# A change to a kernel

A Trainium2 kernel in raw Bass. Each change is traced through the code before it is run; then its result is given, and at the end why.

## The inputs

The reference program's inputs, by name, type and shape:

~~~text
x: float32 [3125, 256]
src: int32 [53125]
dst: int32 [53125]
edge_attr_3: float32 [53125, 3]
edge_type_8: int32 [53125]
L0_gnn_Wl1: float32 [256, 256]
L0_gnn_Wr1: float32 [256, 256]
L0_gnn_att1: float32 [4, 64]
L0_gnn_b1: float32 [256]
L0_gnn_Wl2: float32 [256, 256]
L0_gnn_Wr2: float32 [256, 256]
L0_gnn_att2: float32 [1, 256]
L0_gnn_b2: float32 [256]
L0_ffn_W_fx: float32 [256, 512]
L0_ffn_b_fx: float32 [512]
L0_ffn_W_x: float32 [256, 512]
L0_ffn_b_x: float32 [512]
L0_ffn_W_slice: float32 [64, 64]
L0_ffn_b_slice: float32 [64]
L0_ffn_W_q: float32 [64, 64]
L0_ffn_W_k: float32 [64, 64]
L0_ffn_W_v: float32 [64, 64]
L0_ffn_W_out: float32 [512, 256]
L0_ffn_b_out: float32 [256]
L0_ffn_temperature: float32 [1, 8, 1, 1]
L1_gnn_weight: float32 [8, 256, 256]
L1_gnn_h_bias: float32 [256]
L1_gnn_loop_weight: float32 [256, 256]
L1_ffn_W_gat: float32 [256, 16]
L1_ffn_att_src: float32 [4, 4]
L1_ffn_att_dst: float32 [4, 4]
L1_ffn_b_gat: float32 [16]
L1_ffn_ln_gamma: float32 [16]
L1_ffn_ln_beta: float32 [16]
L1_ffn_W1: float32 [4, 256, 512]
L1_ffn_b1: float32 [4, 512]
L1_ffn_W2: float32 [4, 512, 256]
L1_ffn_b2: float32 [4, 256]
L1_ffn_edge_index: int32 [2, 65536]
L2_gnn_W1: float32 [256, 256]
L2_gnn_b1: float32 [256]
L2_gnn_W2: float32 [256, 256]
L2_gnn_b2: float32 [256]
L2_ffn_router_w: float32 [32, 256]
L2_ffn_router_b: float32 [32]
L2_ffn_W1: float32 [32, 256, 64]
L2_ffn_b1: float32 [32, 64]
L2_ffn_W2: float32 [32, 64, 256]
L2_ffn_b2: float32 [32, 256]
L3_gnn_W: float32 [256, 256]
L3_gnn_a_src: float32 [8, 32]
L3_gnn_a_dst: float32 [8, 32]
L3_gnn_edge_W: float32 [256, 3]
L3_gnn_edge_b: float32 [256]
L3_gnn_bias: float32 [256]
L3_ffn_Wg: float32 [256, 8]
L3_ffn_bg: float32 [8]
L3_ffn_W1: float32 [8, 256, 1024]
L3_ffn_b1: float32 [8, 1024]
L3_ffn_W2: float32 [8, 1024, 256]
L3_ffn_b2: float32 [8, 256]
~~~

## The kernel

This version passes the check below. Parts that the changes do not touch are left out, as marked.

~~~python
from contextlib import ExitStack
import numpy as np
import concourse.bass as bass
from concourse import mybir
F = mybir.dt.float32
BF = mybir.dt.bfloat16
I32 = mybir.dt.int32
U32 = mybir.dt.uint32
U16 = mybir.dt.uint16
ALU = mybir.AluOpType
ACT = mybir.ActivationFunctionType
AX = mybir.AxisListType.X
PE_ENGINE = mybir.EngineType.PE
DVE_ENGINE = mybir.EngineType.DVE
ACT_ENGINE = mybir.EngineType.Activation
N = 3125
NB = 25
D = 256
# ... lines 19 to 24 left out
class Sem:
    def __init__(self, sem, step, first=0):
        self.sem, self.step, self.first = sem, step, first
        self.n = self.base = 0
    def up(self):
        self.n += 1
        return self.step
    def at(self, k):
        assert k > 0
        return self.first + (self.base + k) * self.step
    def now(self):
        return self.first + self.n * self.step
class Ring:
    def __init__(self, nc, name, size):
        self.slots = [Sem(nc.alloc_semaphore(f"{name}{i}"), 16) for i in range(size)]
    def sem(self, t):
        return self.slots[t % len(self.slots)].sem
    def up(self, t):
        return self.slots[t % len(self.slots)].up()
    def at(self, t):
        s = self.slots[t % len(self.slots)]
        return s.at(t // len(self.slots) + 1)
class Kernel:
    def __init__(self, nc):
        self.nc = nc
        self.sems, self.rings, self.names = {}, {}, 0
        self.idle, self.lasting = [], set()
        self.bounds = {}
        self.edges = ExitStack()
        self.sums = nc.alloc_psum_tensor("ps", [128, 8 * 512], F)
        self.ps = [self.sums[:, 512 * i:512 * (i + 1)] for i in range(8)]
    def sem(self, name, step=1, lasting=False):
        if name not in self.sems:
            if self.idle and not lasting:
                old = min(self.idle, key=Sem.now)
# ... lines 60 to 66 stand in the diff
    def ring(self, name, size):
        if name not in self.rings:
            self.rings[name] = Ring(self.nc, name, size)
        return self.rings[name]
    def begin(self):
        self.idle += [s for name, s in self.sems.items() if name not in self.lasting]
        self.sems = {name: s for name, s in self.sems.items() if name in self.lasting}
        for s in self.sems.values():
            s.base = s.n
        for r in self.rings.values():
            for s in r.slots:
                s.base = s.n
    def nm(self, s):
        self.names += 1
        return f"{s}_{self.names}"
    def alloc(self, es):
        def sb(n, shape, dt=F):
            return es.enter_context(self.nc.sbuf_tensor(self.nm(n), shape, dt))
# ... lines 85 to 87 left out
def fence(k):
    nc, met = k.nc, k.sem("fence_met", lasting=True)
    nc.vector.drain().then_inc(met.sem, met.up())
    nc.scalar.drain().then_inc(met.sem, met.up())
    nc.tensor.drain().then_inc(met.sem, met.up())
    nc.sync.drain().then_inc(met.sem, met.up())
    nc.vector.wait_ge(met.sem, met.now())
    nc.scalar.wait_ge(met.sem, met.now())
    nc.tensor.wait_ge(met.sem, met.now())
    nc.sync.wait_ge(met.sem, met.now())
    nc.gpsimd.wait_ge(met.sem, met.now())
def chain(k, op, *args, **kw):
    done = k.sem("vector_step", lasting=True)
    k.nc.vector.wait_ge(done.sem, done.now())
    return op(*args, **kw).then_inc(done.sem, done.up())
def step(k, ins):
    done = k.sem("vector_step", lasting=True)
    return ins.then_inc(done.sem, done.up())
def after_steps(k, engine):
    done = k.sem("vector_step", lasting=True)
    engine.wait_ge(done.sem, done.now())
def bc(ap, shape):
    return ap.to_broadcast(shape)
# ... lines 111 to 114 left out
def mm(k, out, lhsT, rhs, start=True, stop=True):
    return k.nc.tensor.matmul(out, lhsT, rhs, start=start, stop=stop, skip_group_check=True)
# ... lines 117 to 124 left out
    def __init__(self, k, engine, offs, top, least=0):
        self.k, self.engine, self.offs, self.top, self.least = k, engine, offs, top, least
        self.at = None
# ... lines 128 to 135 left out
def constants(k):
    nc = k.nc
    al = nc.alloc_sbuf_tensor
# ... lines 139 to 144 left out
    k.iof = al("iof", [128, 128], F)
# ... lines 146 to 152 left out
        gp = nc.gpsimd
        gp.wait_ge(set_up.sem, set_up.at(2))
        gp.affine_select(out=k.ident[:, :], in_=k.ident[:, :], compare_op=ALU.not_equal, fill=1.0, base=0,
                         pattern=[[-1, 128]], channel_multiplier=1).then_inc(made.sem, made.up())
        gp.affine_select(out=k.ltri[:, :], in_=k.ones[:, :], compare_op=ALU.is_gt, fill=0.0, base=0,
                         pattern=[[1, 128]], channel_multiplier=-1).then_inc(made.sem, made.up())
        gp.affine_select(out=k.lmask[:, :], in_=k.ones[:, :], compare_op=ALU.is_gt, fill=0.0, base=0,
                         pattern=[[-1, 128]], channel_multiplier=1).then_inc(made.sem, made.up())
# ... lines 161 to 166 left out
    def vector():
        vec = nc.vector
        vec.memset(k.ones[:, :], 1.0).then_inc(set_up.sem, set_up.up())
        vec.memset(k.ident[:, :], 0.0).then_inc(set_up.sem, set_up.up())
        vec.wait_ge(made.sem, made.at(6))
        vec.wait_ge(set_up.sem, set_up.at(2))
        vec.tensor_copy(k.ltrib[:, :], k.ltri[:, :])
        vec.tensor_copy(k.onesb[:, :], k.ones[:, :])
        vec.tensor_copy(k.identb[:, :], k.ident[:, :])
        vec.tensor_copy(k.io4[:, :, :], bc(k.iof[:, :].unsqueeze(2), [128, 128, 4]))
# ... lines 177 to 179 left out
class Graph:
    def __init__(self, k, name, E, T, TS, bits):
        self.name, self.T, self.bits, self.half = name, T, bits, 64.0 * E
        self.C = (T + 127) // 128
        self.flags = edge_flags_dram(k, name, T, TS)
        self.rows = k.dram(f"dst_rows_{name}", (T * 128,), BF)
        al = k.alloc(k.edges)
        self.st = al(f"st_{name}", [128, 26])
        self.dl = al(f"dl_{name}", [128, T])
        self.src = al(f"src_{name}", [128, T], U32)
        self.blk = al(f"blk_{name}", [128, self.C])
# ... lines 191 to 210 left out
        sb = k.alloc(es)
        self.first = sb("keys", [128, 1, 512])
        self.later = sb("keys", [128, 2, 512])
        self.unsorted = k.dram("unsorted", (128, 2 * 512))
        self.dst = [sb("dst", [128, n]) for n in (416, 512)]
        self.table = k.dram("attr_rows", (128 * 416, 4))
        self.rows = sb("attrs", [128, 416, 4])
# ... lines 218 to 226 left out
        self.blk = [g.blk for g in graphs]
        self.blk128 = [g.blk128 for g in graphs]
        self.window = [g.window for g in graphs]
def make_keys(k, e, a, x, wl):
    nc = k.nc
    vec, act, sp = nc.vector, nc.scalar, nc.sync
    J = 416
    ei = a['L1_ffn_edge_index']
    with ExitStack() as es:
        sb = k.alloc(es)
# ... lines 237 to 239 left out
        at = sb("at", [128, J, 3])
        far, whole, low = sb("far", [128, 512]), sb("whole", [128, 512], I32), sb("low", [128, 512], I32)
        head = sb("head", [128, 512], I32)
        first = sb("first", [128, 3])
# ... lines 244 to 246 left out
        src_put, put = k.sem("sources_put"), k.sem("attrs_put")
# ... lines 248 to 267 left out
        def scalar():
            act.wait_ge(loaded_at.sem, loaded_at.at(len(parts_at)))
            act.copy(e.rows[:, :, 1:4], at[:, :, :]).then_inc(put.sem, put.up())
# ... lines 271 to 281 left out
        def beyond(key, bits, scale, base):
            end = (1 << 30) | (4095 << bits)
# ... lines 284 to 324 left out
class Sorter:
# ... lines 326 to 343 left out
        k, vec = self.k, self.k.nc.vector
# ... lines 345 to 360 left out
    def turned_merges(self, i, at, d):
        k, vec = self.k, self.k.nc.vector
        self.turns.append(at)
        to, steps = [], []
        for g in range(self.NL + 1):
            if g < self.NL:
                vec.wait_ge(self.turned.sem, self.turned.at(self.NL * i + g + 1))
                out, bank = self.pair[1 - at][:, g, :], k.ps[self.banks(i, g)]
# ... lines 369 to 389 left out
        k, vec = self.k, self.k.nc.vector
        ii, bit, sign, turn = self.ii, self.bit, self.sign, self.turn
        at = 0
# ... lines 393 to 414 left out
        at = 1 - at
# ... lines 416 to 435 left out
        self.at = at
class FirstTable:
    def __init__(self, k, es, x, h, xT, wl, table):
        sb = k.alloc(es)
        self.k, self.xT, self.wl, self.table = k, xT, wl, table
# ... lines 441 to 443 left out
        self.sums, self.squares = sb("sums", [128, NB]), sb("squares", [128, NB])
# ... lines 445 to 449 left out
        self.summed, self.meant, self.squared = k.sem("row_sums"), k.sem("row_means"), k.sem("row_squares")
# ... lines 451 to 478 left out
        k, vec = self.k, self.k.nc.vector
# ... lines 480 to 540 left out
def sort_keys(k, e, m, n, rows):
    nc = k.nc
    vec, act, pe = nc.vector, nc.scalar, nc.tensor
    with ExitStack() as es:
        sb = k.alloc(es)
# ... lines 546 to 554 left out
        signed, summed = k.sem("blocks_signed"), k.sem("signs_summed")
# ... lines 556 to 568 left out
        def scalar():
            rows.spreads()
            for i in range(52):
                dst, b = e.dst[i // 26], i % 26
                if i >= 2:
                    act.wait_ge(signed.sem, signed.at(i - 1))
                act.activation(junk[:, i % 2, 0:dst.shape[1]], dst[:, :], ACT.Sign, bias=e.bias[:, b:b + 1],
                               accum_out=e.signs[:, i:i + 1]).then_inc(signed.sem, signed.up())
            rows.scalar()
# ... lines 578 to 582 left out
        def vector():
            vec.memset(zeros[:, :], 0.0).then_inc(zeros_set.sem, zeros_set.up())
            rows.small()
            for _ in sorter.steps(between):
                pass
            e.sorted_keys = sorter.pair[sorter.at]
        def tiles_of(g, j):
            S, st, C = e.starts[:, 26 * j:26 * j + 26], g.st, g.C
# ... lines 591 to 643 left out
    vec, C = k.nc.vector, g.C
# ... lines 645 to 647 left out
        ins = vec.tensor_scalar(dl[:, c, :], hi[:, c, :], g.blk128[:, c:c + 1], None, ALU.subtract)
# ... lines 649 to 653 left out
    chain(k, vec.scalar_tensor_tensor, out=flags[:, :, :], in0=hi[:, 0:C, :], scalar=-FILL, in1=match[:, 0:C, :],
          op0=ALU.add, op1=ALU.mult)
    after_steps(k, vec)
    vec.tensor_scalar(flags[:, :, :], flags[:, :, :], FILL, None, ALU.add).then_inc(flagged.sem, flagged.up())
def place_keys(k, e, m):
    nc = k.nc
    vec, act, pe, gp, sp = nc.vector, nc.scalar, nc.tensor, nc.gpsimd, nc.sync
    C = m.C
    with ExitStack() as es:
        sb = k.alloc(es)
# ... lines 664 to 666 left out
        match, dl, flags, src, typ = (sb(n, [128, C, 128]) for n in ("match", "dl", "flags", "low", "low"))
        dlb = sb("dlb", [128, C, 128], BF)
        stored, fetched = k.sem("keys_stored", 16), k.ring("keys_fetched", 2).slots[0]
        split, put = k.sem("keys_split"), k.sem("rows_rounded")
# ... lines 671 to 687 left out
        def vector():
# ... lines 689 to 697 left out
            vec.scalar_tensor_tensor(out=typ[:, :, :], in0=low[:, :, :], scalar=3200.0, in1=src[:, :, :],
                                     op0=ALU.mult, op1=ALU.add).then_inc(split.sem, split.up())
# ... lines 700 to 702 left out
        def scalar():
            act.wait_ge(split.sem, split.at(1))
            act.copy(dlb[:, :, :], dl[:, :, :]).then_inc(put.sem, put.up())
        def tensor():
            for i, of in enumerate((dl, src, typ)):
                pe.wait_ge(split.sem, split.at(i + 1))
# ... lines 709 to 717 left out
class LaterLists:
    AT = 46
    def __init__(self, k, es):
        self.k, self.m, self.n = k, k.first, k.second
        sb = k.alloc(es)
        self.sorter = Sorter(k, sb, 2, lambda i, g: 6 + g)
        self.sorter.unsorted = sb("keys", [128, 2, 512])
        self.loaded = k.sem("later_keys_loaded", 16, lasting=True)
# ... lines 726 to 729 left out
        self.keys_n, self.keys_m = sb("keys", [128, n.C, 128], I32), sb("keys", [128, m.C, 128], I32)
        self.hi, self.own, self.low = (sb(x, [128, n.C, 128], I32) for x in ("hi", "own", "low"))
        self.match, self.dl, self.flags, self.src = (sb(x, [128, n.C, 128]) for x in ("match", "dl", "flags", "low"))
        self.ids = sb("ids", [128, m.C, 128])
        self.dlb = sb("dlb", [128, n.C, 128], BF)
# ... lines 735 to 738 left out
    def joined(self):
        k = self.k
        self.sorter.turned = k.sem("later_keys_turned")
        self.stored, self.fetched = k.sem("keys_stored", 16), k.ring("keys_fetched", 2).slots[1]
        self.split, self.put = k.sem("keys_split"), k.sem("rows_rounded")
# ... lines 744 to 748 left out
        k, gp = self.k, self.k.nc.gpsimd
# ... lines 750 to 754 left out
    def sync(self):
# ... lines 756 to 758 left out
            sp.dma_start(k.sorted_lists[of][0:512, :].rearrange("(p c) j -> p (c j)", p=128),
                         pair[:, g, :]).then_inc(self.stored.sem, self.stored.up())
        sp.wait_ge(self.put.sem, self.put.at(1))
        store_tiles(k, self.n.rows, self.n, self.dlb, self.lists_stored)
# ... lines 763 to 772 stand in the diff
                told = next(self.work, "sorted")
                if told == "to be turned":
                    self.rounds.setdefault(i, []).append(len(self.sorter.made) - 1)
                    return
                if told == "sorted":
                    self.ended, self.ended_at = self.sorter.done.now(), i
                    assert i <= self.AT - 4, i
                    return
        elif i >= self.AT + 2:
            self.place(i - self.AT - 2)
    def place(self, u):
        k, vec, low = self.k, self.k.nc.vector, self.low
        if u == 0:
            vec.wait_ge(self.fetched.sem, self.fetched.at(self.n.C + self.m.C))
# ... lines 787 to 792 stand in the diff
            vec.wait_ge(self.split.sem, self.split.at(2))
            chain(k, vec.tensor_scalar, low[:, 0:4, :], self.keys_m[:, :, :], 65535, None, ALU.bitwise_and)
            after_steps(k, vec)
            vec.tensor_copy(self.ids[:, :, :], low[:, 0:4, :]).then_inc(self.split.sem, self.split.up())
        if 2 <= u < 5:
            out = (self.n.dl, self.n.src, k.ids)[u - 2]
# ... lines 799 to 804 left out
    def tensor(self, i):
# ... lines 806 to 809 left out
        if 0 <= u < 3:
            of = (self.dl, self.src, self.ids)[u]
            pe.wait_ge(self.split.sem, self.split.at(u + 1))
# ... lines 813 to 817 left out
def gather_attrs(k, n=None):
    gp, ring, cast = k.nc.gpsimd, k.attr_ring, k.attr_cast
    end = k.T if n is None else k.attrs_begun + n
    for t in range(k.attrs_begun, end):
        spot = k.attr_spot[:, t % len(ring.slots):t % len(ring.slots) + 1]
        if t >= len(ring.slots):
            gp.wait_ge(ring.sem(t), ring.slots[t % len(ring.slots)].now())
        gp.tensor_copy(spot, k.ids[:, t:t + 1]).then_inc(cast.sem, cast.up())
        gp.wait_ge(cast.sem, cast.now())
        gather(k, k.attr[:, t, :], k.attr_rows, spot, 53248).then_inc(ring.sem(t), ring.up(t))
    k.attrs_begun = end
def ring_done(k, engine, ring):
    for s in ring.slots:
        if s.n:
            engine.wait_ge(s.sem, s.now())
def tile_blocks(k, T, st, blk, offsets):
    vec, pe = k.nc.vector, k.nc.tensor
    halves = [(0, min(T, 512))] + ([(512, T)] if T > 512 else [])
    with ExitStack() as es:
        sb = k.alloc(es)
        first = sb("first", [24, 24])
# ... lines 839 to 842 left out
        def vector():
            chain(k, vec.tensor_tensor, first[:, :], st[0:24, 1:25], k.ident[0:24, 0:24], ALU.mult)
# ... lines 845 to 849 left out
            for h, (u, v) in enumerate(halves):
                step(k, vec.tensor_copy(blk[:, u:v], k.ps[h][:, 0:v - u]))
            after_steps(k, vec)
            for i, (w, o) in enumerate(offsets):
                vec.tensor_scalar(o, blk[32 * i:32 * i + 1, :], float(w), None, ALU.mult)
# ... lines 855 to 862 left out
def both_graphs(k, a, x):
    m = Graph(k, "m", 53248 // 128, 440, 448, 15)
    n = Graph(k, "n", 512, 536, 544, 12)
    al = k.alloc(k.edges)
# ... lines 867 to 874 stand in the diff
    k.attr_spot = al("attr_spot", [128, 16], U32)
    k.attr_cast = k.sem("attr_index_cast", lasting=True)
    k.attr = al("attr", [128, m.T, 4])
    k.pairs = k.dram("pair_counts", (32 * PAIRS, 1))
    k.pairs_cleared = k.sem("pairs_cleared", 16, lasting=True)
    k.pairs_sent, k.pairs_begun = k.ring("pairs_sent", 8), 0
    k.index_cast = k.sem("pair_index_cast", lasting=True)
# ... lines 882 to 885 left out
    sb = k.alloc(k.layer)
    k.h, k.xT, k.brow = sb("h", [128, NB * D]), sb("xT", [128, 2, 3200]), sb("brow", [128, D])
    k.first_table = k.dram("xl_g1", (3200, D))
    with ExitStack() as es:
# ... lines 890 to 893 left out
        place_keys(k, e, m)
        k.unsorted, k.sorted_lists = e.unsorted, e.sorted
        k.attr_rows, k.attr_ring, k.attrs_begun = e.table, k.ring("attrs_gathered", 16), 0
# ... lines 897 to 903 stand in the diff
    with ExitStack() as es:
        s = k.alloc(es)("sent", [TS - T + 1, 128])
        k.begin()
        cleared, stored = k.sem("edges_cleared"), k.sem("sentinels_stored", 16)
        def vector():
            nc.vector.memset(s[:, :], -7.0).then_inc(cleared.sem, cleared.up())
# ... lines 910 to 920 left out
def to_rows(k, src, C, dram, dt=F):
    nc = k.nc
    with ExitStack() as es:
        buf = k.alloc(es)("rows", [128, 4, 128], dt)
        k.begin()
        turned, kept, stored = k.sem("turned"), k.sem("turn_kept"), k.ring("rows_stored", 4)
# ... lines 927 to 934 left out
        def scalar():
            for a in range(n):
                w = min(128, C - 128 * a)
                nc.scalar.wait_ge(turned.sem, turned.at(a + 1))
                if a >= 4:
                    nc.scalar.wait_ge(stored.sem(a), stored.at(a - 4))
                nc.scalar.copy(buf[0:w, a % 4, :], k.ps[a % 2][0:w, 0:128]).then_inc(kept.sem, kept.up())
# ... lines 942 to 953 left out
def seg_softmax(k, L, H, C, T, flags, M=None):
    nc = k.nc
    vec, act, pe, sp = nc.vector, nc.scalar, nc.tensor, nc.sync
# ... lines 957 to 960 left out
    G = len(spans)
    Lj = L.rearrange("p (q j) -> p j q", j=J)
    Mj = None if M is None else M.rearrange("p (q j) -> p j q", j=J)
    with ExitStack() as es:
        sb = k.alloc(es)
# ... lines 966 to 970 left out
        ends = sb("ends", [128, n])
        first, last = sb("first", [128, n]), begins
# ... lines 973 to 1123 left out
    vec, act, pe = nc.vector, nc.scalar, nc.tensor
# ... lines 1125 to 1128 left out
        sb = k.alloc(es)
# ... lines 1130 to 1229 left out
class Scores:
# ... lines 1231 to 1234 left out
    def place(self, b):
        h = 512 // self.n
        return self.k.ps[4 + b // h][:, self.n * (b % h):self.n * (b % h) + self.n]
# ... lines 1238 to 1243 left out
    def blocks(self, xT, b0, w):
# ... lines 1245 to 1260 left out
class Ahead:
    def __init__(self, k, es):
        self.k, self.sb = k, k.alloc(es)
        self.begun = k.sem("weights_ahead", 16, lasting=True)
# ... lines 1265 to 1272 left out
    def close(self):
        self.upto = self.begun.now()
# ... lines 1275 to 1277 left out
def run_warm(k, bank, n):
    for _ in range(n):
        mm(k, k.ps[bank][:, :], k.ident[:, :], k.tiles[:, 0:512])
def project_rows(k, xT, w, M, projected, taken, at=0):
# ... lines 1282 to 1291 left out
            ins.then_inc(projected.sem, projected.up())
            i += 1
def onehots(k, buf, dl, t):
    return k.nc.vector.tensor_tensor(buf, bc(k.iof[:, :].unsqueeze(1), [128, 4, 128]),
# ... lines 1296 to 1304 stand in the diff
        sb = k.alloc(es)
# ... lines 1306 to 1368 stand in the diff
    nc = k.nc
    vec, act, pe, gp, sp = nc.vector, nc.scalar, nc.tensor, nc.gpsimd, nc.sync
    S, R, RO, V = 4, 6, 4, D + H * (1 if own is None else 2)
    counts = H == 4
    V1 = V + 1 if counts else V
    G = T // S
    with ExitStack() as es:
        sb = k.alloc(es)
        k.begin()
        g = sb("g", [128, R * S, max(V1, W)])
        oh = sb("oh", [128, RO * S, 128])
        acc = sb("acc", [128, NB * 265])
        rden = sb("rden", [128, NB, H])
        top = sb("top", [128, NB, H])
        both = sb("both", [128, 2, NB, H])
        bank, room, ends = sb("bank", [1, T], I32), sb("room", [1, T], U16), sb("ends", [1, NB], U16)
        av = ex.rearrange("p (h t) -> p t h", h=H)
        mv = None if M is None else M.rearrange("p (h t) -> p t h", h=H)
        reloaded, marked_p = k.ring("group_reloaded", 6), k.sem("onehots_made_p")
        marked, weighed = k.sem("onehots_made"), k.sem("rows_weighed")
        tile_summed, emptied = k.sem("tile_summed"), k.sem("bank_emptied")
        listed, ones_set = k.sem("banks_listed"), k.sem("ones_set")
        shifted, powered = k.sem("logits_shifted"), k.sem("numerators_made")
        shares, own_weighed = k.sem("shares_made"), k.sem("own_weighed")
        block_kept = k.sem("block_kept")
        summed_none, emptied_all = tile_summed.now() + 1, emptied.now() + 1
        bank_of = Offsets(k, PE_ENGINE, bank, 7 * 512)
        room_for = Offsets(k, PE_ENGINE, room, emptied_all + 18, emptied_all)
        end_of = Offsets(k, ACT_ENGINE, ends, summed_none + T, summed_none)
        a3 = acc[:, :].rearrange("p (b c) -> p b c", b=NB)
# ... lines 1399 to 1404 left out
        def wait_group(eng, i):
            eng.wait_ge(tile_summed.sem, tile_summed.at(S * i + S + 1))
# ... lines 1407 to 1414 left out
        def lists():
            vec.tensor_scalar(bank[:, :], k.blocks, 7, 9, ALU.bitwise_and,
                              ALU.logical_shift_left).then_inc(listed.sem, listed.up())
            vec.tensor_scalar(room[:, :], k.blocks, float(emptied_all - 7), float(emptied_all), ALU.add,
                              ALU.max).then_inc(listed.sem, listed.up())
            vec.tensor_scalar(ends[:, 0:NB - 1], k.first.st[0:1, 1:NB], float(summed_none), None,
                              ALU.add).then_inc(listed.sem, listed.up())
            vec.memset(ends[:, NB - 1:NB], summed_none + T).then_inc(listed.sem, listed.up())
        def vector():
# ... lines 1424 to 1431 left out
            vec.wait_ge(emptied.sem, emptied.at(NB + 1))
# ... lines 1433 to 1479 left out
        def mark(engine, i, tiles, done):
            if i >= RO:
                wait_group(engine, i - RO)
            for t in range(S * i + tiles.start, S * i + tiles.stop):
                place = oh[:, t % (RO * S), :]
# ... lines 1485 to 1504 left out
        def scalar():
            act.copy(k.sums[:, :], bc(k.iof[:, 0:1], [128, 8 * 512])).then_inc(emptied.sem, emptied.up())
            act.wait_ge(listed.sem, listed.at(4))
            for b in range(NB):
                end = end_of(b)
# ... lines 1510 to 1521 left out
        def tensor():
# ... lines 1523 to 1527 left out
            for i in range(G):
# ... lines 1529 to 1532 left out
                for t in range(S * i, S * i + S):
                    place, room_made = bank_of(t), room_for(t)
# ... lines 1535 to 1543 left out
class DstMarks:
    def __init__(self, k, es, rows, T, done, R=3):
        sb = k.alloc(es)
        self.k, self.rows, self.T, self.done, self.R = k, rows, T, done, R
        self.rowb = sb("rowb", [128, 2, 2048], BF)
        self.oh = sb("ohT", [128, R, 512], BF)
        self.loaded, self.marked = k.ring("dst_rows_loaded", 2), k.sem("dst_marked")
# ... lines 1551 to 1560 left out
    def mark(self, i):
        vec, c = self.k.nc.vector, i // 4
        if i % 4 == 0:
            vec.wait_ge(self.loaded.sem(c), self.loaded.at(c))
        if i >= self.R:
            self.done(vec, i - self.R)
        vec.tensor_scalar(self.oh[:, i % self.R, :], self.rowb[:, c % 2, 512 * (i % 4):512 * (i % 4) + 512],
                          self.k.pidx[:, 0:1], None, ALU.is_equal).then_inc(self.marked.sem, self.marked.up())
# ... lines 1569 to 1572 left out
        sb = k.alloc(es)
# ... lines 1574 to 1582 left out
        self.ends = sb("ends", [128, 3])
# ... lines 1584 to 1597 left out
        k, vec = self.k, self.k.nc.vector
# ... lines 1599 to 1616 left out
        k, vec = self.k, self.k.nc.vector
        part, spot, at = self.part, self.spot, k.pair_at
# ... lines 1619 to 1641 left out
        k, vec = self.k, self.k.nc.vector
# ... lines 1643 to 1651 left out
        chain(k, vec.scalar_tensor_tensor, out=k.pair_count[:, :], in0=self.same[:, :], scalar=self.ends[:, 2:3],
              in1=k.pair_count[:, :], op0=ALU.mult, op1=ALU.add)
def scatter_counts(k, n):
    gp, ring, cast = k.nc.gpsimd, k.pairs_sent, k.index_cast
    S = k.pair_spot.shape[1]
# ... lines 1657 to 1665 left out
def gatv2_logits(k, T, table, xr3, Wr, wr, att_row, att, bias, brow, H, L, kept, sums, h3, own, x):
    nc = k.nc
    vec, act, pe, gp, sp = nc.vector, nc.scalar, nc.tensor, nc.gpsimd, nc.sync
    G, R = T // 4, 4 if H == 4 else 6
    with ExitStack() as es:
        sb = k.alloc(es)
# ... lines 1672 to 1676 left out
        gathered, stored = k.ring("group_gathered", 6).slots, k.ring("group_stored", 6)
        joined, scaled, relued = k.sem("rows_joined"), k.sem("rows_scaled"), k.sem("leaky_made")
        weighed, summed = k.sem("rows_weighed"), k.sem("heads_summed")
        off = Offsets(k, PE_ENGINE, k.off768, 24 * 3 * D)
        marks = DstMarks(k, es, k.m_rows, T, lambda eng, i: eng.wait_ge(joined.sem, joined.at(i + 1)), 5)
        runs = PairCounts(k, es) if H == 4 else None
        ends = DstRows(k, sums, wr, h3, xr3, r[:, 0, :, :])
# ... lines 1684 to 1686 left out
        def bank(t):
            return k.ps[(t // 2) % 8][:, D * (t % 2):D * (t % 2) + D]
# ... lines 1689 to 1739 left out
        def scalar():
            ends.scalar()
            for i in range(G):
                act.wait_ge(joined.sem, joined.at(i + 1))
                if i >= 3:
                    act.wait_ge(summed.sem, summed.at(i - 2))
                for u in range(2):
                    act.activation(half(i, u), rows(i, u), ACT.Copy,
                                   scale=0.2).then_inc(scaled.sem, scaled.up())
# ... lines 1749 to 1813 left out
    vec, sp = nc.vector, nc.sync
    with ExitStack() as es:
        sb = k.alloc(es)
# ... lines 1817 to 1830 left out
        def vector():
            for b in range(NB):
                vec.wait_ge(projected.sem, projected.at(b + 1))
                vec.tensor_copy(h3[:, b, :], k.ps[2 + b % 4][:, 0:D]).then_inc(taken.sem, taken.up())
# ... lines 1835 to 1854 left out
        vec, xT = self.k.nc.vector, self.xT
# ... lines 1856 to 1865 left out
    def scalar(self):
        act = self.k.nc.scalar
        for i in range(NB + 1):
            if i < NB:
                act.wait_ge(self.projected.sem, self.projected.at(i + 1))
                act.copy(self.part(i, 0), self.ps(i)).then_inc(self.part_a.sem, self.part_a.up())
            if i >= 1:
                act.wait_ge(self.taken.sem, self.taken.at(i))
                act.copy(self.part(i - 1, 1), self.rest[:, (i - 1) % 4, :]).then_inc(self.part_a.sem, self.part_a.up())
def gat_layer(k, table, kept, xT, Wr, att, bias, brow, H, acc, x=None):
    T, TS = k.T, k.TS
    with ExitStack() as es:
        sb = k.alloc(es)
# ... lines 1879 to 1890 left out
    pe, vec, act = k.nc.tensor, k.nc.vector, k.nc.scalar
# ... lines 1892 to 1932 left out
    vec, act = nc.vector, nc.scalar
# ... lines 1934 to 1953 left out
        def scalar():
            for b in range(NB):
                act.wait_ge(biased.sem, biased.at(b + 1))
                if b >= 4:
                    act.wait_ge(made.sem, made.at(b - 3))
                act.activation(e[:, b % 4, :], h3[:, b, :], ACT.Exp).then_inc(powered.sem, powered.up())
                kept_a(b)
# ... lines 1961 to 1966 left out
    sb = k.alloc(k.pair_lists)
# ... lines 1968 to 1976 left out
        table = k.dram("xl_g2", (3200, D))
# ... lines 1978 to 1982 left out
    vec, act, pe, sp = nc.vector, nc.scalar, nc.tensor, nc.sync
    with ExitStack() as es:
        sb = k.alloc(es)
# ... lines 1986 to 2002 left out
        rows = xn.rearrange("p (b c) -> p b c", b=NB)
# ... lines 2004 to 2046 left out
        def scalar():
            for i in range(4):
                act.wait_ge(turned.sem, turned.at(i + 1))
                act.copy(wxT[:, i, :], k.ps[i][:, 0:D]).then_inc(turn_kept.sem, turn_kept.up())
            for b in range(NB):
                act.wait_ge(shifted.sem, shifted.at(b + 1))
                for h in range(8):
                    w = sw[:, b, 64 * h:64 * h + 64]
                    ins = act.activation(w, w, ACT.Exp, bias=mx[:, b % 4, h:h + 1], accum_out=total[:, b % 4, h:h + 1])
                ins.then_inc(powered.sem, powered.up())
# ... lines 2057 to 2098 left out
def slice_attention(k, a, Pm, pp):
    nc = k.nc
    vec, act, pe, sp = nc.vector, nc.scalar, nc.tensor, nc.sync
    with ExitStack() as es:
        sb = k.alloc(es)
# ... lines 2104 to 2110 left out
        st = sb("st", [128, 4, D + 1])
# ... lines 2112 to 2118 left out
        at = sb("at", [64, 8, 64])
# ... lines 2120 to 2139 left out
        def bank(b, h):
            return k.ps[b][0:64, 64 * h:64 * h + 64]
# ... lines 2142 to 2222 left out
        def scalar():
            act.wait_ge(shifted.sem, shifted.at(1))
            act.activation(at[:, :, :], at[:, :, :], ACT.Exp).then_inc(powered.sem, powered.up())
# ... lines 2226 to 2232 left out
    vec, act, pe = nc.vector, nc.scalar, nc.tensor
    with ExitStack() as es:
        sb = k.alloc(es)
# ... lines 2236 to 2265 left out
        def scalar():
            for b in range(NB):
                act.wait_ge(turned.sem, turned.at(b + 1))
                if b >= 4:
                    act.wait_ge(applied.sem, applied.at(b - 3))
                act.copy(wT[:, b % 4, :, :].rearrange("p a b -> p (a b)"),
                         k.ps[4 + b % 3][:, :]).then_inc(kept.sem, kept.up())
        def vector():
            vec.wait_ge(loaded.sem, loaded.at(1))
            for b in range(NB):
                vec.wait_ge(applied.sem, applied.at(b + 1))
                vec.tensor_tensor(x3[:, b, :], x3[:, b, :], k.ps[2 + b % 2][:, 0:D],
                                  ALU.add).then_inc(taken.sem, taken.up())
                vec.wait_ge(taken.sem, taken.at(b + 1))
                vec.tensor_tensor(x3[:, b, :], x3[:, b, :], bo[:, :], ALU.add)
# ... lines 2281 to 2286 left out
        sb = k.alloc(es)
# ... lines 2288 to 2298 left out
def relation_tables(k, x, xT, table, later, ahead, w, wl, brow):
    nc = k.nc
    vec, act, sp = nc.vector, nc.scalar, nc.sync
    s = float(np.sqrt(np.float32(0.5)))
    with ExitStack() as es:
        sb = k.alloc(es)
# ... lines 2305 to 2341 left out
        def wait_slot(eng, i):
            if i >= 6:
                eng.wait_ge(stored.sem(i), stored.slots[i % 6].at(2 * (i // 6)))
        def vector():
# ... lines 2346 to 2348 left out
            vec.wait_ge(later.loaded.sem, later.loaded.now())
# ... lines 2350 to 2360 left out
        def scalar():
            for i in range(1, 4 * NB, 2):
                act.wait_ge(projected.sem, projected.at(i + 1))
                wait_slot(act, i)
                act.copy(buf[:, i % 6, :], k.ps[2 + i % 4][:, :]).then_inc(kept_a.sem, kept_a.up())
# ... lines 2366 to 2370 left out
def stage_l1_gnn(k, x, a):
    s = float(np.sqrt(np.float32(0.5)))
    table = k.dram("hx_rel", (8 * 3200, D))
    scatter_counts(k, 120)
    second_lists(k)
    with ExitStack() as es:
        h = k.alloc(es)("h", [128, NB * D])
        with ExitStack() as e1:
            later = LaterLists(k, e1)
            with ExitStack() as e2:
# ... lines 2381 to 2385 left out
                        k.nc.sync.dma_start(w[:, c, D * r:D * (r + 1)], a['L1_gnn_weight'][r, 128 * c:128 * (c + 1), :]
                                            ).then_inc(ahead.begun.sem, ahead.begun.up())
                wl = ahead.matrix("wl", a['L1_gnn_loop_weight'], D)
                brow = ahead.row("brow", a['L1_gnn_h_bias'], D)
# ... lines 2390 to 2396 stand in the diff
def top2_weights(k, mv, dn, w0, w1):
    nc = k.nc
    vec, act = nc.vector, nc.scalar
    subtracted, powered = k.sem("top2_subtracted"), k.sem("top2_powered")
    def vector():
        after_steps(k, vec)
        vec.tensor_tensor(dn[:, :], mv[:, :, 1], mv[:, :, 0], ALU.subtract).then_inc(subtracted.sem, subtracted.up())
        vec.wait_ge(powered.sem, powered.at(1))
        step(k, vec.tensor_scalar(dn[:, :], w1, 1.0, None, ALU.add))
        chain(k, vec.reciprocal, w0, dn[:, :])
        chain(k, vec.tensor_tensor, w1, w1, w0, ALU.mult)
    def scalar():
        act.wait_ge(subtracted.sem, subtracted.at(1))
        act.activation(w1, dn[:, :], ACT.Exp).then_inc(powered.sem, powered.up())
# ... lines 2411 to 2413 left out
    vec = k.nc.vector
# ... lines 2415 to 2421 left out
    vec = k.nc.vector
    with ExitStack() as es:
        sb = k.alloc(es)
# ... lines 2425 to 2432 left out
        def vector():
            top_scores(k, mv, mi, sc)
            chain(k, vec.tensor_copy, mf[:, :, :], mi[:, :, 0:2])
            top2_weights(k, mv, dn, w[:, :, 0], w[:, :, 1])
            chain(k, vec.tensor_tensor, gates, io, bc(mf[:, :, 0:1], [128, NB, E]), ALU.is_equal)
            chain(k, vec.tensor_tensor, gates, gates, bc(w[:, :, 0:1], [128, NB, E]), ALU.mult)
            chain(k, vec.tensor_tensor, t1[:, :, :], io, bc(mf[:, :, 1:2], [128, NB, E]), ALU.is_equal)
            chain(k, vec.tensor_tensor, t1[:, :, :], t1[:, :, :], bc(w[:, :, 1:2], [128, NB, E]), ALU.mult)
            chain(k, vec.tensor_tensor, gates, gates, t1[:, :, :], ALU.add)
# ... lines 2442 to 2444 left out
    T = k.second.T
    k.gate_lists = ExitStack()
    sb = k.alloc(k.gate_lists)
# ... lines 2448 to 2452 left out
def finish_second(k):
# ... lines 2454 to 2457 left out
    with ExitStack() as e2:
        blk = k.alloc(e2)("blk", [128, T])
# ... lines 2460 to 2505 left out
def gate_logits(k, a, T, table, gs, ad3, L, xT, ys):
# ... lines 2507 to 2513 left out
    with ExitStack() as es:
# ... lines 2515 to 2523 left out
        gathered, cut = k.ring("group_gathered", 6).slots, k.sem("values_cut")
# ... lines 2525 to 2528 left out
        off = Offsets(k, PE_ENGINE, k.n12, 24 * 12)
# ... lines 2530 to 2704 left out
def add_experts(k, x, gates, outputs):
# ... lines 2706 to 2710 left out
    added = k.sem("outputs_added")
# ... lines 2712 to 2715 left out
    def vector():
        for b in range(NB):
            outputs.wait(vec, b)
            for e in range(E):
                if e >= 1:
                    vec.wait_ge(added.sem, added.at(E * b + e))
                vec.scalar_tensor_tensor(out=x3[:, b, :], in0=outputs.y[:, b % R, e, :], scalar=gates[:, b, e:e + 1],
                                         in1=x3[:, b, :], op0=ALU.mult, op1=ALU.add).then_inc(added.sem, added.up())
# ... lines 2724 to 2890 left out
        def scalar():
            act.wait_ge(shifted.sem, shifted.at(2))
            act.activation(both[:, :, :, :], both[:, :, :, :], ACT.Exp).then_inc(powered.sem, powered.up())
            act.wait_ge(var_made.sem, var_made.at(1))
            act.activation(mu[:, :], mu[:, :], ACT.Sqrt).then_inc(root_made.sem, root_made.up())
# ... lines 2896 to 2942 left out
    def vector():
        vec.tensor_scalar(dinv[:, :], k.degree[:, :], 1.0, None, ALU.add).then_inc(var_made.sem, var_made.up())
        vec.wait_ge(root_made.sem, root_made.at(1))
        vec.reciprocal(dinv[:, :], dinv[:, :])
    def scalar():
        act.wait_ge(var_made.sem, var_made.at(1))
        act.activation(dinv[:, :], dinv[:, :], ACT.Sqrt).then_inc(root_made.sem, root_made.up())
# ... lines 2950 to 3276 left out
    def vector(self):
        k, vec = self.k, self.k.nc.vector
        vec.wait_ge(self.biases.sem, self.biases.at(6))
        vec.wait_ge(self.cleared.sem, self.cleared.at(1))
        split_biases(k, self.bs, self.bf)
        self.ahead.wait(vec)
        self.all_made(vec)
        for b0, b1, of in self.places():
            step(k, vec.tensor_tensor(self.out[:, b0:b1, :], of, bc(self.bias[:, :].unsqueeze(1), [128, b1 - b0, self.n]),
                                      ALU.add))
# ... lines 3287 to 3484 left out
            def vector():
                k.begin()
                top_scores(k, mv, mi, lg)
                chain(k, nc.vector.tensor_copy, mf[:, :], mi[:, :, 0])
# ... lines 3489 to 3553 left out
        def scalar():
            for b in range(NB + 1):
                if b < NB:
                    act.wait_ge(projected.sem, projected.at(b + 1))
                    act.copy(h3[:, b, 0, :], ps(b)).then_inc(part_a.sem, part_a.up())
                if b >= 1:
                    act.wait_ge(subtracted.sem, subtracted.at(b))
                    act.copy(h3[:, b - 1, 1, :], rest[:, (b - 1) % 4, :]).then_inc(part_a.sem, part_a.up())
# ... lines 3562 to 3921 left out
        def scalar():
            for t in range(T):
                for h in range(2):
                    act.wait_ge(hid.sem, hid.at(2 * t + h + 1))
                    if t >= 2:
                        act.wait_ge(hid_turned.sem, hid_turned.at(2 * (t - 2) + h + 1))
                    act.activation(hb[:, t % 2, 512 * h:512 * (h + 1)], k.ps[1 + 2 * (t % 2) + h][:, :],
                                   ACT.Gelu).then_inc(hid_kept.sem, hid_kept.up())
# ... lines 3930 to 3935 left out
def add_two(k, x3, ys, weight):
    nc = k.nc
    vec, sp = nc.vector, nc.sync
    S, R = 5, 6
# ... lines 3940 to 4021 left out
            def vector():
                k.begin()
                top_scores(k, mv, mi, sc)
                chain(k, nc.vector.tensor_copy, mf[:, :, :], mi[:, :, 0:2].rearrange("p b k -> p k b"))
# ... lines 4026 to 4066 left out
~~~

## The check

Each version is built for the chip and then run in the instruction-level simulator with its race detector on. The run must end, and the outputs must be finite and agree with the reference within bounds. A version can fail by a data race, a semaphore race, a deadlock, NaN or inf, wrong values, a read of memory that it has not written, or a refusal by the build. The simulator fills memory that was never written with NaN and refuses most reads of bytes that still belong to an earlier tile.

## Change 1, to the kernel above

~~~diff
--- before.py
+++ after.py
@@ -60,7 +60,7 @@
                 self.idle.remove(old)
                 self.sems[name] = Sem(old.sem, step, old.now())
             else:
-                self.sems[name] = Sem(self.nc.alloc_semaphore(name), step)
+                self.sems[name] = Sem(self.nc.alloc_semaphore(self.nm(name)), step)
             if lasting:
                 self.lasting.add(name)
         return self.sems[name]
@@ -763,10 +763,6 @@
         sp.wait_ge(self.flagged.sem, self.flagged.at(1))
         store_tiles(k, self.n.flags[128:128 + 128 * self.n.T], self.n, self.flags, self.lists_stored)
         sp.wait_ge(self.lists_stored.sem, self.lists_stored.at(4))
-    def scalar(self):
-        act = self.k.nc.scalar
-        act.wait_ge(self.split.sem, self.split.at(1))
-        act.copy(self.dlb[:, :, :], self.dl[:, :, :]).then_inc(self.put.sem, self.put.up())
     def vector(self, i):
         if self.ended is None:
             for _ in range(3):
@@ -787,6 +783,8 @@
             tile_places(k, self.n, self.keys_n, self.hi, self.own, self.match, self.dl, self.flags, self.split,
                         self.flagged)
         if u == 1:
+            vec.wait_ge(self.split.sem, self.split.at(1))
+            vec.tensor_copy(self.dlb[:, :, :], self.dl[:, :, :]).then_inc(self.put.sem, self.put.up())
             chain(k, vec.tensor_scalar, low[:, :, :], self.keys_n[:, :, :], 4095, None, ALU.bitwise_and)
             after_steps(k, vec)
             vec.tensor_copy(self.src[:, :, :], low[:, :, :]).then_inc(self.split.sem, self.split.up())
@@ -867,8 +865,8 @@
     k.T, k.T2, k.first, k.second = m.T, n.T, m, n
     k.TS, k.TS2 = 448, 544
     k.degree = al("degree", [128, NB])
-    offs = al("offs_m", [97, m.T], I32)
-    k.off256, k.off768, k.off24, k.blocks = (offs[32 * i:32 * i + 1, :] for i in range(4))
+    offs = al("offs_m", [65, m.T], I32)
+    k.off768, k.off24, k.blocks = (offs[32 * i:32 * i + 1, :] for i in range(3))
     k.dlA, k.xsrc = m.dl, m.src
     k.xtyp = al("xtyp", [128, m.T], U32)
     k.ids = al("ids", [128, m.T])
@@ -897,7 +895,7 @@
         k.sorted_edges = e.sorted[0]
     with ExitStack() as es:
         blk = k.alloc(es)("blk_m", [128, m.T])
-        tile_blocks(k, m.T, m.st, blk, ((256, k.off256), (768, k.off768), (24, k.off24), (1, k.blocks)))
+        tile_blocks(k, m.T, m.st, blk, ((768, k.off768), (24, k.off24), (1, k.blocks)))
 def edge_flags_dram(k, name, T, TS):
     nc = k.nc
     d = k.dram(f"dsts_{name}", (128 * (TS + 2),))
@@ -1296,9 +1294,9 @@
                                      bc(dl[:, t:t + 4].unsqueeze(2), [128, 4, 128]), ALU.is_equal)
 def is_kept(t):
     return t % 4 >= 2
-def seg_sum(k, T, table, rows, idx, dl, offs, acc, later, meanwhile):
+def seg_sum(k, T, table, rows, idx, dl, acc, later, meanwhile):
     nc = k.nc
-    vec, pe, gp = nc.vector, nc.tensor, nc.gpsimd
+    vec, act, pe, gp = nc.vector, nc.scalar, nc.tensor, nc.gpsimd
     S, R = 8, 4
     G = T // S
     with ExitStack() as es:
@@ -1306,63 +1304,79 @@
         k.begin()
         g = sb("g", [128, R * S, D])
         oh = sb("oh", [128, 3 * S, 128])
-        off = Offsets(k, DVE_ENGINE, offs, 24 * D)
-        gathered, summed = k.ring("group_gathered", 6).slots, k.sem("sums_of_group", lasting=True)
+        bank, room, ends = sb("bank", [1, T], I32), sb("room", [1, T], U16), sb("ends", [1, NB], U16)
+        a3 = acc.rearrange("p (b c) -> p b c", b=NB)
+        gathered = k.ring("group_gathered", 6).slots
         def pool(first, last):
             for i in range(first, last):
                 if i >= R:
-                    gp.wait_ge(summed.sem, summed.at(i - R + 1))
+                    wait_group(gp, i - R)
                 if first:
                     later.pool(i)
                 for t in range(S * i, S * i + S):
                     gather(k, g[:, t % (R * S), :], table, idx[:, t:t + 1],
                            rows).then_inc(gathered[i % R].sem, gathered[i % R].up())
+        def lists():
+            vec.tensor_scalar(bank[:, :], k.blocks, 3, 9, ALU.bitwise_and,
+                              ALU.logical_shift_left).then_inc(listed.sem, listed.up())
+            vec.tensor_scalar(room[:, :], k.blocks, float(emptied_all - 3), float(emptied_all), ALU.add,
+                              ALU.max).then_inc(listed.sem, listed.up())
+            vec.tensor_scalar(ends[:, 0:NB - 1], k.first.st[0:1, 1:NB], float(summed_none), None,
+                              ALU.add).then_inc(listed.sem, listed.up())
+            vec.memset(ends[:, NB - 1:NB], summed_none + T).then_inc(listed.sem, listed.up())
         def vector():
-            step(k, vec.memset(acc[:, :], 0.0))
-            after_steps(k, vec)
-            for i in range(G + 2):
-                if i >= 2:
-                    add(i - 2)
-                if i < G:
-                    mark(i)
-                    later.vector(i)
+            lists()
+            for i in range(G):
+                mark(i)
+                later.vector(i)
+        def wait_group(eng, i):
+            eng.wait_ge(tile_summed.sem, tile_summed.at(S * i + S + 1))
         def mark(i):
             if i >= 3:
-                vec.wait_ge(summed.sem, summed.at(i - 2))
+                wait_group(vec, i - 3)
             for t in range(S * i, S * i + S, 4):
                 ins = onehots(k, oh[:, t % (3 * S):t % (3 * S) + 4, :], dl, t)
             ins.then_inc(marked.sem, marked.up())
-        def bank(t):
-            return k.ps[(t // 2) % 6][:, D * (t % 2):D * (t % 2) + D]
-        def add(i):
-            vec.wait_ge(summed.sem, summed.at(i + 1))
-            for t in range(S * i, S * i + S):
-                d = acc[:, bass.ds(off(t), D)]
-                if t >= 1:
-                    vec.wait_ge(added.sem, added.at(t))
-                vec.tensor_tensor(d, d, bank(t), ALU.add).then_inc(added.sem, added.up())
+        def place(b):
+            return k.ps[b % 4][:, 0:D]
+        def scalar():
+            act.copy(k.sums[:, 0:4 * 512], bc(k.iof[:, 0:1], [128, 4 * 512])).then_inc(emptied.sem, emptied.up())
+            act.wait_ge(listed.sem, listed.at(4))
+            for b in range(NB):
+                end = end_of(b)
+                act.wait_ge(tile_summed.sem, end)
+                act.copy(a3[:, b, :], place(b)).then_inc(block_kept.sem, block_kept.up())
+                act.wait_ge(block_kept.sem, block_kept.at(b + 1))
+                act.copy(place(b), bc(k.iof[:, 0:1], [128, D])).then_inc(emptied.sem, emptied.up())
         def tensor():
+            pe.wait_ge(listed.sem, listed.at(4))
+            pe.drain().then_inc(tile_summed.sem, tile_summed.up())
             for i in range(G):
                 pe.wait_ge(marked.sem, marked.at(i + 1))
                 later.tensor(i)
                 pe.wait_ge(gathered[i % R].sem, gathered[i % R].at(S * (i // R + 1)))
                 for t in range(S * i, S * i + S):
-                    if t >= 12 and t % 2 == 0:
-                        pe.wait_ge(added.sem, added.at(t - 10))
-                    ins = mm(k, bank(t), oh[:, t % (3 * S), :], g[:, t % (R * S), :])
-                ins.then_inc(summed.sem, summed.up())
+                    at, room_made = bank_of(t), room_for(t)
+                    pe.wait_ge(emptied.sem, room_made)
+                    mm(k, k.sums[:, bass.ds(at, D)], oh[:, t % (3 * S), :], g[:, t % (R * S), :], start=False,
+                       stop=False).then_inc(tile_summed.sem, tile_summed.up())
         pool(0, R)
         bases = [q.base for q in gathered]
         meanwhile()
         k.begin()
         for q, base in zip(gathered, bases):
             q.base = base
-        marked, added = k.sem("onehots_made"), k.sem("tile_added")
+        marked, listed = k.sem("onehots_made"), k.sem("banks_listed")
+        tile_summed, emptied, block_kept = k.sem("tile_summed"), k.sem("bank_emptied"), k.sem("block_kept")
+        summed_none, emptied_all = tile_summed.now() + 1, emptied.now() + 1
+        bank_of = Offsets(k, PE_ENGINE, bank, 3 * 512)
+        room_for = Offsets(k, PE_ENGINE, room, emptied_all + 21, emptied_all)
+        end_of = Offsets(k, ACT_ENGINE, ends, summed_none + T, summed_none)
         later.joined()
         pool(R, G)
         vector()
         later.sync()
-        later.scalar()
+        scalar()
         tensor()
         fence(k)
 def seg_mean(k, T, dl, ex, out, H, kept, W=D, least=1.0e-30, M=None, own=None, x=None):
@@ -2390,7 +2404,7 @@
                 ahead.close()
                 normed_rows(k, x, h[:, :], xT)
                 relation_tables(k, x, xT, table, later, ahead, w, wl, brow)
-            seg_sum(k, k.T, table, 8 * 3200, k.xtyp, k.dlA, k.off256, h, later, lambda: finish_second(k))
+            seg_sum(k, k.T, table, 8 * 3200, k.xtyp, k.dlA, h[:, :], later, lambda: finish_second(k))
         k.begin()
         k.nc.vector.scalar_tensor_tensor(out=x, in0=h[:, :], scalar=s, in1=x, op0=ALU.mult, op1=ALU.add)
         fence(k)
~~~

### Trace

1. The diff, hunk by hunk.
 - `Kernel.sem`: a newly allocated semaphore is named through `self.nm(name)`.
 - `LaterLists.scalar` is removed: the ACT copy of `dl` to `dlb`, with its wait on `split` and increment of `put`.
 - `LaterLists.place`, `u == 1`: the same copy and increment on the Vector engine, after a wait on `split.at(1)`.
 - `both_graphs`: `offs_m` shrinks from 97 to 65 partitions; `off256` disappears; `off768`, `off24` and `blocks` move to partitions 0, 32 and 64.
 - `tile_blocks` call: three offsets instead of four.
 - `seg_sum`: no `offs`; PSUM accumulation in banks 0 to 3; new tiles `bank`, `room`, `ends`; semaphores `banks_listed`, `tile_summed`, `bank_emptied`, `block_kept`; ACT evacuates blocks.
 - `stage_l1_gnn`: passes `h[:, :]` and no offsets.

2. Semaphore names. `alloc_semaphore(self.nm(name))` gives `name_k`, unique by the counter, while the dictionary key stays `name`. A semaphore taken from `idle` keeps its hardware counter and takes `first = old.now()`. Could a recreated name collide in the old form? Renaming removes that possibility. This closes.

3. `dlb` on VectorE. Who writes `dl`? `tile_places` runs at `u == 0` with `self.split` as its argument; its `split` increment is partly unseen, yet the removed ACT code used the same `split.at(1)` for `dl`. The new `vec.wait_ge(self.split.sem, self.split.at(1))` precedes the read. The increment belongs to a Vector instruction issued earlier, so the wait can be met. `put` goes up once, and `sp.wait_ge(self.put.sem, self.put.at(1))` in `sync` is still met. `dl` is fp32 in SBUF and `dlb` bf16, both `[128, n.C, 128]`, so the copy is a legal cast. The next instruction writes `low`, while `dl` and `flags` are separate tiles; `self.src` has the name "low" but is a separate allocation. Nothing overwrites `dlb` here.

4. `offs_m`. Three views at partitions 0, 32 and 64 fit 65 rows. `tile_blocks` writes `o` from `blk[32 * i:32 * i + 1, :]`, so input and output start in the same quadrant. `k.blocks` now sits at partition 64, and the offset `(1, k.blocks)` gives it the block number, as before. `Offsets` reads registers from an SBUF row; `off768` and `off24` change partition only. Printed users name them by attribute. `seg_mean` reads `k.blocks` with output `bank` at partition 0: one tensor input, so no quadrant clause applies between two SBUF inputs.

5. The lists. For block b, `bank` is `(b & 3) << 9`, between 0 and 1536, matching the bound `3 * 512`; int32 input and output with bitwise operations are the form `seg_mean` has with 7. `room` is max(b + emptied_all − 3, emptied_all): b = 0..3 gives emptied_all, b = 4 gives emptied_all + 1, b = 24 gives emptied_all + 21. The bound is `emptied_all + 21`, so it agrees; the sister code has 24 − 7 = 17 beside a bound of 18, which is looser by one. `ends[b]` is `st[b + 1] + summed_none`, where `st` row 0 columns 1..24 are the tile starts, and column 24 is T + summed_none. `listed` rises four times and both readers wait for `at(4)`. U16 holds these values unless counts exceed 65535; with T near 440 and 8 increments, reused semaphores hold at most several thousand.

6. Does `room` agree with the emptying order? `emptied` gets 1 from the first ACT copy, which fills banks 0 to 3, so `emptied_all = now() + 1` is met then. Block b's emptying adds one more. Block 4 shares bank 0 with block 0 and waits for emptied_all + 1, after block 0 was emptied. Block 24 waits for emptied_all + 21, which follows the emptying of block 20 (21 blocks). This closes.

7. `has_written`. The matmuls are `start=False`, so they add where the bit is set and overwrite where it is clear. ACT writes the bank with `iof[:, 0:1]`, column 0 of an iota, whose fill line is left out; its use in `onehots` compares it with row numbers, so column 0 is 0. With the seed 0, either bit state gives the right sum, as the Trainium skill's PSUM page states. After the first tile the bits in columns 0:256 are set; the second tile accumulates. For block 4, ACT zeroes data and the bits remain set; it adds onto 0. This closes.

8. Count of `tile_summed`. `pe.drain().then_inc` raises it by 1, so its value is `now + 1 = summed_none`; then each tile adds 1. After block b's last tile the value is summed_none + end. ACT waits for exactly this. `wait_group(i)` waits `at(S * i + S + 1)`: for i = 0, 1 + 8 tiles. This is the right number. Since `wait_group` uses `tile_summed`, the helper is called only after `k.sem("tile_summed")` creates it: `pool(0, R)` has i < 4, which does not reach `wait_group`. Likewise `lists` and `scalar` run later.

9. Bank conflicts. Could ACT read bank b % 4 while PE writes it? PE moves from block b to b + 1, another bank, and bank b % 4 is reused only with `room` passed. ACT's `act.copy(a3...)` starts once `end` tiles completed. For block b the wait passes when block b ended; PE may then be in block b + 1, a different bank. PE at block b + 4 waits for `room` of b emptied. This closes. The first ACT copy covers 4 banks before any matmul, since PE waits on `emptied_all`. Other PSUM users are `later`: its sorter turns with `lambda i, g: 6 + g`, banks 6 and 7; `later.tensor`'s lines are partly left out, and the old `bank(t)` used banks 0 to 5 beside it, so its banks there lay outside 0 to 5 or were ordered by unseen lines.

10. What precedes the ACT copy? `meanwhile()` is `finish_second`, whose final lines are left out; `tile_blocks` reads `k.ps[h]` on the Vector engine. The old matmuls on banks 0 to 5 had no printed wait but `marked`, itself after Vector work. The new ACT copy waits on nothing. Is there a fence between? `finish_second`'s body allocates scoped SBUF tiles, and the new tensors' names reuse `k.begin()` afterwards, which recycles semaphores; recycling without a fence or a wait between could already race. The pattern of every closing `fence(k)` supports an ordered start.

11. ACT and `acc`. `h` was written by `normed_rows`, read before; `acc` was cleared by the Vector engine formerly, now ACT overwrites every block 0..24, including empty ones, which copy zeros. `NB * D` = 6400 columns are covered by 25 copies of 256. `act.copy(place(b), ...)` waits `block_kept.at(b + 1)`, closing the write after read. The final fence drains ACT, so `h` is complete before the `scalar_tensor_tensor`.

12. Deadlock. PE waits `marked(i + 1)`, Vector waits `tile_summed` for group i − 3, Pool for i − R. ACT's queue has only `scalar()`, no longer the `put` copy, which would have stood behind or before the block loop: hence its move to Vector. Vector's `place` at `u == 1` waits only on Vector's own `split`; SP waits on `put`. No cycle appears. `lists()` waits on nothing, so `listed` rises early.

13. Space: `bank`, `room` and `ends` cost about 1760 + 880 + 50 bytes a partition. Removed rows free nothing per partition, as `offs_m` has one width. The total cannot be formed here.

14. Weighing. The riskiest new access is ACT's unguarded write of banks 0 to 3 after `finish_second`, closed only by a fence whose lines are left out. The printed counts, banks and seeds agree throughout, so the forecast is that the version passes.

Verdict before the run: it passes the check (chance of passing: 77 in 100).

### Result

The version passed the check.

## Why change 1 passed

A near version failed with a data race:

~~~text
PsumBankConflict: PSUM bank conflict (core 0): Activation READ(ps) and the earlier PE WRITE(ps) both use PSUM bank 0, partitions 0-31, and nothing orders them: the earlier instruction is PE instruction #5675 and engine Activation is only synchronized with PE instructions through #5669.
Prior Instruction I-50033 :  PE Matmult out=[dt.float32@ps_set:R[PE_tmp_50031][[4096, 128], [1, 256]]] in=[dt.float32@g_258_set+5888:[[8192, 128], [1, 256]], dt.float32@oh_259_set+2944:[[3072, 128], [1, 128]]] start_tensor_calc=False stop_tensor_calc=False tile_size=(128, 128) tile_position=(0, 0)  update:S[attrs_put_61]++1
[cut]
~~~

From that version to this one:

~~~diff
--- before.py
+++ after.py
@@ -1318,7 +1318,7 @@
                            rows).then_inc(gathered[i % R].sem, gathered[i % R].up())
         def lists():
-            vec.tensor_scalar(bank[:, :], k.blocks, 7, 8, ALU.bitwise_and,
+            vec.tensor_scalar(bank[:, :], k.blocks, 3, 9, ALU.bitwise_and,
                               ALU.logical_shift_left).then_inc(listed.sem, listed.up())
-            vec.tensor_scalar(room[:, :], k.blocks, float(emptied_all - 7), float(emptied_all), ALU.add,
+            vec.tensor_scalar(room[:, :], k.blocks, float(emptied_all - 3), float(emptied_all), ALU.add,
                               ALU.max).then_inc(listed.sem, listed.up())
             vec.tensor_scalar(ends[:, 0:NB - 1], k.first.st[0:1, 1:NB], float(summed_none), None,
@@ -1339,7 +1339,7 @@
             ins.then_inc(marked.sem, marked.up())
         def place(b):
-            return k.sums[:, D * (b % 8):D * (b % 8) + D]
+            return k.ps[b % 4][:, 0:D]
         def scalar():
-            act.copy(k.sums[:, 0:8 * D], bc(k.iof[:, 0:1], [128, 8 * D])).then_inc(emptied.sem, emptied.up())
+            act.copy(k.sums[:, 0:4 * 512], bc(k.iof[:, 0:1], [128, 4 * 512])).then_inc(emptied.sem, emptied.up())
             act.wait_ge(listed.sem, listed.at(4))
             for b in range(NB):
@@ -1370,6 +1370,6 @@
         tile_summed, emptied, block_kept = k.sem("tile_summed"), k.sem("bank_emptied"), k.sem("block_kept")
         summed_none, emptied_all = tile_summed.now() + 1, emptied.now() + 1
-        bank_of = Offsets(k, PE_ENGINE, bank, 7 * D)
-        room_for = Offsets(k, PE_ENGINE, room, emptied_all + 18, emptied_all)
+        bank_of = Offsets(k, PE_ENGINE, bank, 3 * 512)
+        room_for = Offsets(k, PE_ENGINE, room, emptied_all + 21, emptied_all)
         end_of = Offsets(k, ACT_ENGINE, ends, summed_none + T, summed_none)
         later.joined()
~~~

The change could most easily have broken where ACT evacuates one block's sum while PE starts the next block. Two lines keep them apart: `return k.ps[b % 4][:, 0:D]` on the reading side, and the list made with `3, 9, ALU.bitwise_and`, which gives column `(b & 3) * 512`. Any four consecutive blocks lie in four different 2 KiB banks, so blocks b + 1 to b + 3 are in other banks than block b. PE returns to the bank at block b + 4, for which `room` is emptied_all + b + 1, reached only after ACT has refilled block b's place.

The near version packed blocks 256 columns apart (`7, 8`, `k.sums[:, D * (b % 8):...]`), two to a bank. Its `room` protected only the same columns, eight blocks on. ACT's wait for `end` covers block b's tiles, not the later ones. The message fits: nothing orders ACT's read of bank 0 and the write to it by PE instruction #5675, and ACT is synchronized only through #5669. Likely ACT was copying the first block of a pair while PE summed the second; the message does not name the blocks.

The deciding rule is in the message and the Trainium skill's PSUM page, which agree: two engines may not touch one bank and quadrant at once. The page adds that disjoint columns collide too.

On a chip. No chip run of this version is shown, and a pass in the simulator leaves that open.

The trace in hindsight. The forecast was right. Step 9 decided it: consecutive blocks lie in different banks; step 6 supplies the `room` count for reuse.

Two steps contain false words. Step 10: "had no printed wait but `marked`"; the old loop also printed `pe.wait_ge(gathered[i % R].sem, ...)`, and `added.at(t - 10)` from t = 12 on even t. Its "the new tensors' names reuse `k.begin()`" is wrong too: the tiles are allocated before `meanwhile()`, and what is made after the second `k.begin()` is the semaphores. Step 12: "waits only on Vector's own `split`"; at `u == 1`, `chain` and `after_steps` also wait on `vector_step`, which closes without a cycle.

Steps 3, 7, 9, 10 and 12 rest partly on left-out lines: the `split` increment, the fill of `iof`, the banks of `later.tensor`, the end of `finish_second`, Pool's waits. The fence in step 10 is a guess. The pass settles those doubts for the simulator.

To carry over. When accumulation moves into PSUM and another engine evacuates finished blocks while TensorE continues, check that the block being read and the blocks TensorE may write meanwhile lie in different banks (or at least in different quadrants), not merely in different columns.
